# A change to a kernel

A Trainium2 kernel in raw Bass. Each change is traced through the code before it is run; then its result is given, and at the end why.

## The inputs

The reference program's inputs, by name, type and shape:

~~~text
x: float32 [64, 128, 128]
ctx_512: float32 [64, 77, 64]
L0_attn_W_in: float32 [512, 128]
L0_attn_b_in: float32 [512]
L0_attn_W_x: float32 [40, 256]
L0_attn_b_x: float32 [40]
L0_attn_W_dt: float32 [256, 8]
L0_attn_b_dt: float32 [256]
L0_attn_A_log: float32 [256, 16]
L0_attn_D: float32 [256]
L0_attn_W_out: float32 [128, 256]
L0_attn_b_out: float32 [128]
L0_xattn_ln1_g: float32 [128]
L0_xattn_ln1_b: float32 [128]
L0_xattn_ln2_g: float32 [128]
L0_xattn_ln2_b: float32 [128]
L0_xattn_a1_wq: float32 [16, 128, 32]
L0_xattn_a1_wk: float32 [16, 128, 32]
L0_xattn_a1_wv: float32 [16, 128, 32]
L0_xattn_a1_li1_w: float32 [512, 128]
L0_xattn_a1_li1_b: float32 [128]
L0_xattn_a1_lnx_g: float32 [128]
L0_xattn_a1_lnx_b: float32 [128]
L0_xattn_a1_lny_g: float32 [128]
L0_xattn_a1_lny_b: float32 [128]
L0_xattn_a1_ln3_g: float32 [128]
L0_xattn_a1_ln3_b: float32 [128]
L0_xattn_a1_li2_w: float32 [128, 512]
L0_xattn_a1_li2_b: float32 [512]
L0_xattn_a1_li3_w: float32 [512, 128]
L0_xattn_a1_li3_b: float32 [128]
L0_xattn_a2_wq: float32 [16, 128, 32]
L0_xattn_a2_wk: float32 [16, 64, 32]
L0_xattn_a2_wv: float32 [16, 64, 32]
L0_xattn_a2_li1_w: float32 [512, 128]
L0_xattn_a2_li1_b: float32 [128]
L0_xattn_a2_lnx_g: float32 [128]
L0_xattn_a2_lnx_b: float32 [128]
L0_xattn_a2_lny_g: float32 [64]
L0_xattn_a2_lny_b: float32 [64]
L0_xattn_a2_ln3_g: float32 [128]
L0_xattn_a2_ln3_b: float32 [128]
L0_xattn_a2_li2_w: float32 [128, 512]
L0_xattn_a2_li2_b: float32 [512]
L0_xattn_a2_li3_w: float32 [512, 128]
L0_xattn_a2_li3_b: float32 [128]
L0_ffn_W_r: float32 [128, 128]
L0_ffn_W_k: float32 [128, 128]
L0_ffn_W_v: float32 [128, 128]
L0_ffn_mu_r: float32 [128]
L0_ffn_mu_k: float32 [128]
L1_attn_q1_w: float32 [128, 128]
L1_attn_k1_w: float32 [128, 128]
L1_attn_k2_w: float32 [128, 128]
L1_attn_gw_w: float32 [1, 8]
L1_attn_sw_w: float32 [1, 8]
L1_attn_c_proj_w: float32 [128, 128]
L1_xattn_Wq: float32 [128, 128]
L1_xattn_bq: float32 [128]
L1_xattn_Wk: float32 [64, 128]
L1_xattn_bk: float32 [128]
L1_xattn_Wv: float32 [64, 128]
L1_xattn_bv: float32 [128]
L1_xattn_Wo: float32 [128, 128]
L1_xattn_bo: float32 [128]
L1_ffn_centroids: float32 [8, 128]
L1_ffn_gamma: float32 [8, 128]
L1_ffn_beta: float32 [8, 128]
L1_ffn_W1: float32 [8, 512, 128]
L1_ffn_b1: float32 [8, 512]
L1_ffn_W2: float32 [8, 128, 512]
L1_ffn_b2: float32 [8, 128]
~~~

## The kernel

This version passes the check below. Parts that the changes do not touch are left out, as marked.

~~~python
from contextlib import ExitStack
import numpy as np
import concourse.bass as bass
from concourse import mybir
F32 = mybir.dt.float32
BF16 = mybir.dt.bfloat16
ALU = mybir.AluOpType
ACT = mybir.ActivationFunctionType
AX = mybir.AxisListType
T = 128
C = 128
P = 128
GROUP = 4
GT = GROUP * T
EPS = 1e-5
def needed(count):
    return not (isinstance(count, int) and count <= 0)
# ... lines 18 to 35 left out
    def bank(self, name):
        return self.stack.enter_context(self.nc.psum_tensor(f"{self.name}_{name}", [P, 512], F32))
# ... lines 38 to 48 left out
class Weights:
# ... lines 50 to 62 left out
    def view(self, tile, name):
        at, (rows, cols) = self.at[name]
        return tile[0:rows, at : at + cols]
# ... lines 66 to 80 left out
def ssm_phase(nc, env, name, wd, w):
# ... lines 82 to 85 left out
    with Phase(nc, name) as ph:
        wt = ph.sb("wt", [P, w.n])
        V = lambda k: w.view(wt, k)
        ident, w_in, b_in, w_x, b_x, w_dt, b_dt, a_log, d_skip, w_out, bor, pick = (V(k) for k in (
            "ident", "w_in", "b_in", "w_x", "b_x", "w_dt", "b_dt", "a_log", "d_skip", "w_out", "bor", "pick"))
# ... lines 91 to 135 left out
        def lagged(g, p, lag, slot):
            i = g * N + (p - lag)
            if isinstance(i, int) and not 0 <= i < NG * N:
                return None
            return i, (p - lag) % N, slot if p >= lag else 1 - slot
        def first(g):
# ... lines 142 to 167 left out
        def _(pe):
# ... lines 169 to 190 left out
            def step(g, slot, rng, more):
                for p in rng:
# ... lines 193 to 212 left out
                    if p == 2 and not first(g):
# ... lines 214 to 223 left out
        def _(act):
            act.wait_ge(loaded, 16)
            act.activation(nega[:, :], a_log, ACT.Exp).then_inc(setup, 1)
            def head(g, slot, p):
# ... lines 228 to 251 left out
                if p == 12:
# ... lines 253 to 255 left out
                    act.activation(spl[:, :, :], spl[:, :, :], ACT.Exp, scale=-1.0).then_inc(dt_ready, 1)
                    act.wait_ge(dt_ready, g * DT + 2)
                    act.activation(spl[:, :, :], spl[:, :, :], ACT.Ln, bias=1.0).then_inc(dt_ready, 1)
            def step(g, slot, rng, more):
                for p in rng:
                    if now := lagged(g, p, 0, slot):
# ... lines 262 to 270 left out
                        for half in range(2):
                            o = act.activation(
                                dA[:, n % 2, half * GT:(half + 1) * GT].rearrange("p (b t) -> p b t", b=GROUP)[:, :, 1:T],
                                by_batch(delta[:, s, half, :])[:, :, 1:T], ACT.Exp,
# ... lines 275 to 281 left out
        def _(dve):
            dve.wait_ge(loaded, 16)
            dve.tensor_copy(spread[:, :, :], bcast(pick, 2, P)).then_inc(setup, 1)
# ... lines 285 to 295 left out
            def step(g, slot, rng, more):
                for p in rng:
                    if p == 1 and not first(g):
# ... lines 299 to 320 left out
                    if p == 3 and not first(g):
# ... lines 322 to 326 left out
                    if p == 4 and not first(g):
# ... lines 328 to 334 left out
        def _(pool):
# ... lines 336 to 351 left out
                    pool.wait_ge(split, at + 2)
                    pool.sem_inc(mark, 1)
                    for q in (32, 64):
                        o = pool.tensor_copy(parts[q:q + 32, slot, :], rest[q:q + 32, :])
                    o.then_inc(split, 1)
                    pool.wait_ge(split, at + 3)
                    pool.tensor_tensor(rest[64:96, :], rest[64:96, :], parts[64:96, slot, :], ALU.subtract)\
                        .then_inc(split, 1)
                    pool.wait_ge(split, at + 4)
                    pool.sem_inc(mark, 1)
                    pool.tensor_copy(parts[64:96, slot, :], rest[64:96, :]).then_inc(split, 1)
                    pool.wait_ge(split, at + 5)
                if p == 14:
                    pool.wait_ge(dt_ready, (g + 1) * DT)
                    pool.tensor_tensor(dx[:, slot], delta[:, slot], xi[:, slot], ALU.mult).then_inc(dx_ready, 1)
            def step(g, slot, rng, more):
                for p in rng:
                    if now := lagged(g, p, 0, slot):
                        i, n, s = now
                        if n == 0:
                            pool.wait_ge(dx_ready, g + 1)
                        pool.wait_ge(Bs_ready, i + 1)
                        if needed(i - 1):
                            pool.wait_ge(h_ready, i - 1)
                        pool.tensor_tensor(dBx[:, n % 2, :].rearrange("p (a t) -> p a t", a=2), dx[:, s],
                                           bcast(Bs[:, n % 2, :], 1, 2), ALU.mult).then_inc(dBx_ready, 1)
                    if p == 1 and not first(g):
                        pool.tensor_tensor(xr[:, :, :], X[:, bass.ds((g - 1) * GROUP, GROUP), :], by_batch(bor), ALU.add)\
                            .then_inc(xr_ready, 1)
                    if p == 3 and not first(g):
                        pool.wait_ge(vec, g * VEC)
                        pool.sem_inc(mark, 1)
                        inv_std(pool, power[:, :], mv[:, :, :], rstd[:, :], pool_step, (g - 1) * 2)
                    if more:
                        head(g + 1, 1 - slot, p)
            run(pool, head, step)
def wide_attention_phase(nc, env, name, wd, w, kind):
    X, XB, XC, NG = env["X"], env["XB"], env["XC"], env["NG"]
    own = kind == "self"
    D = 32
    HD = 16 * D
    TK = T if own else env["S"]
    CK = C if own else env["CTX"]
    NT = HD // P
    N = NG * GROUP
    SCALE = float(D) ** -0.5
    with Phase(nc, name) as ph:
        wt = ph.sb("wt", [P, w.n])
        V = lambda k: w.view(wt, k)
        ident, wq, wk, wv, wo, bor, gx, bx, gy, by, sel = (V(k) for k in (
            "ident", "wq", "wk", "wv", "wo", "bor", "gx", "bx", "gy", "by", "sel"))
        bias_q, bias_k, bias_v = ph.sb("bias_q", [P, NT]), ph.sb("bias_k", [P, NT]), ph.sb("bias_v", [P, HD])
        pick = ph.sb("pick", [P, 4, P], BF16)
        ident16 = ph.sb("ident16", [P, P], BF16)
        ones = ph.sb("ones", [P, 32])
        xin = ph.sb("xin", [P, GROUP, C])
        xT = ph.sb("xT", [P, GT])
        qT = ph.sb("qT", [P, 2, NT, GT])
        kT = ph.sb("kT", [P, 2, NT, GROUP * TK])
        v = ph.sb("v", [P, 2, GROUP, HD])
        x1b = ph.sb("x1b", [P, 2, GROUP, C])
        stats = ph.sb("stats", [P, 2, GROUP, 6])
        mv = ph.sb("mv", [P, 2, GROUP, 2])
        rstd = ph.sb("rstd", [P, 2, GROUP])
        power = ph.sb("power", [P, GROUP])
        if own:
            y = ph.sb("y", [P, GROUP, C])
            pm = ph.sb("pm", [P, 4, GT])
        else:
            ctx_t = ph.sb("ctx_t", [P, 2, GROUP, CK])
            cT = ph.sb("cT", [P, GROUP * TK])
        nmax = ph.sb("nmax", [P, 4, 4])
        nsplit = ph.sb("nsplit", [P, 4, 32], BF16)
        nmT = ph.sb("nmT", [P, 2, T], BF16)
# ... lines 426 to 433 stand in the diff
        (loaded, bias_mm, folded, power_set, s1_mm, max_ready, split_ready, turn_mm, nmT_ready, s2_mm, exp_ready,
         mask_ready, sum_mm, ln_ready, rinv_ready, pv_mm, oT_ready, out_mm, out_read, vec, pool_step, x1_normed,
         x1_ready, xin_ready, x1b_ready, proj_mm, by_act, by_dve, xc_ready) = (ph.sem(k) for k in (
             "loaded", "bias_mm", "folded", "power_set", "s1_mm", "max_ready", "split_ready", "turn_mm",
             "nmT_ready", "s2_mm", "exp_ready", "mask_ready", "sum_mm", "ln_ready", "rinv_ready", "pv_mm",
             "oT_ready", "out_mm", "out_read", "vec", "pool_step", "x1_normed", "x1_ready", "xin_ready",
             "x1b_ready", "proj_mm", "by_act", "by_dve", "xc_ready"))
        ctx_in = [ph.sem(f"ctx_in{i}") for i in range(2)]
        mark = ph.sem("mark")
        block = ph.block()
        FOLDED = 10
        jobs = [("x", 0, "act")] + ([] if own else [("c", 0, "act")])
        jobs += [("q", j, "act") for j in range(NT)] + [("k", j, "act") for j in range(NT)]
        jobs += [("v", b, "dve") for b in range(GROUP)]
        NJ = len(jobs)
        FIRST = NJ - 3 * NT
        N_ACT = sum(e == "act" for *_, e in jobs)
        N_DVE = NJ - N_ACT
        VEC = 4 * GROUP
        POOL = 5 if own else 4
        def place(n):
            what, i, _ = jobs[n]
            if what == "x":
                return (2, 0) if own else (1, 1)
            if what == "c":
                return (1, 1)
            at = n - FIRST
            order = [(2, 1)] * 4 + [(3, 0)] * 4 + [(3, 1)] * 4 if own else \
                [(2, 0)] * 3 + [(2, 1)] * 3 + [(3, 0)] * 3 + [(3, 1)] * 3
            return order[at]
        def emptied(n, g):
            what, _, e = jobs[n]
            k = sum(x == e for *_, x in jobs[:n]) + 1
            return (by_act, g * N_ACT + k) if e == "act" else (by_dve, g * N_DVE + k)
        def bank_free(n, g):
            if n >= 2:
                return emptied(n - 2, g)
            last = NJ - 1 if (NJ - 1) % 2 == n else NJ - 2
            return emptied(last, g - 1)
        def run(eng, head, step):
            head(0, 0, None, None)
            step(0, 0, range(GROUP), NG > 1)
            if NG > 2:
                with eng.Fori(1, NG - 2, 2) as g:
                    step(g, 1, range(GROUP), True)
                    step(g + 1, 0, range(GROUP), True)
            if NG > 1:
                step(NG - 1, (NG - 1) % 2, range(GROUP), False)
            step(NG, NG % 2, range(GROUP), False)
        def lagged(g, p, lag, slot):
            n = g * GROUP + (p - lag)
            if isinstance(n, int) and not 0 <= n < N:
                return None
            return n, (g if p >= lag else g - 1), (p - lag) % GROUP, slot if p >= lag else 1 - slot
        @block.sync
        def _(sp):
            sp.dma_start(wt[:, :], wd).then_inc(loaded, 16)
            if not own:
                def fetch(g, slot):
                    if needed((g - 1) * NJ):
                        sp.wait_ge(proj_mm, (g - 1) * NJ)
                    sp.dma_start(ctx_t[0:TK, slot], env["ctx"][:, bass.ds(g * GROUP, GROUP), :]).then_inc(ctx_in[slot], 16)
                fetch(0, 0)
                fetch(1, 1)
                if NG > 2:
                    with sp.Fori(2, NG - 1, 2) as g:
                        fetch(g, 0)
                        fetch(g + 1, 1)
        @block.tensor
        def _(pe):
            pe.wait_ge(loaded, 16)
            for j in range(NT):
                pe.matmul(pj[0][:, j:j + 1], wq[:, j * P:(j + 1) * P], bx)
                pe.matmul(pj[0][:, NT + j:NT + j + 1], wk[:, j * P:(j + 1) * P], by)
            pe.matmul(pj[1][:, 0:HD], V("by128"), wv).then_inc(bias_mm, 1)
            pe.wait_ge(folded, FOLDED)
            def job(g, slot, n):
                what, i, _ = jobs[n]
                bank = pj[n % 2]
                free, count = bank_free(n, g)
                if needed(count):
                    pe.wait_ge(free, count)
                if what == "x":
                    pe.wait_ge(xin_ready, g + 1 if own else 2 * g + 1)
                    for b in range(GROUP):
                        mm = pe.transpose(bank[:, b * T:(b + 1) * T], xin[:, b, :], ident)
                elif what == "c":
                    pe.wait_ge(xin_ready, 2 * g + 2)
                    pe.sem_inc(mark, 1)
                    for b in range(GROUP):
                        mm = pe.transpose(bank[0:CK, b * TK:(b + 1) * TK], ctx_t[0:TK, slot, b, :], ident[0:TK, 0:TK])
                elif what == "q":
                    if i == 0:
                        pe.wait_ge(*emptied(0, g))
                    mm = pe.matmul(bank[:, :], wq[:, i * P:(i + 1) * P], xT[:, :])
                elif what == "k":
                    if i == 0 and not own:
                        pe.wait_ge(*emptied(1, g))
                    src = xT[:, :] if own else cT[0:CK, :]
                    mm = pe.matmul(bank[:, 0:GROUP * TK], wk[0:CK, i * P:(i + 1) * P], src)
                else:
                    src = xT[:, i * T:(i + 1) * T] if own else cT[0:CK, i * TK:(i + 1) * TK]
                    mm = pe.matmul(bank[0:TK, 0:HD], src, wv[0:CK, :])
                mm.then_inc(proj_mm, 1)
            def head(g, slot, p, at):
# ... lines 539 to 560 stand in the diff
                for p in rng:
                    if now := lagged(g, p, 0, slot):
                        n, _, b, s = now
                        if b == 0:
# ... lines 565 to 580 stand in the diff
                            .then_inc(turn_mm, 1)
                    if now := lagged(g, p, 4, slot):
                        n, _, b, s = now
                        pe.wait_ge(oT_ready, n + 1)
                        for j in range(NT):
                            mm = pe.matmul(ob[:, 0:C], oT[:, j, :], wo[:, j * C:(j + 1) * C],
                                           start=(j == 0), stop=(j == NT - 1))
# ... lines 588 to 601 stand in the diff
                        n, gv, b, s = now
                        pe.wait_ge(exp_ready, 4 * n + 4)
                        if ahead := lagged(g, p, 1, slot):
                            pe.wait_ge(nmT_ready, ahead[0] + 1)
                        if needed(n):
                            pe.wait_ge(ln_ready, n)
                        for r in range(4):
                            mm = pe.matmul(sb[32 * r:32 * r + 32, :], ones[0:TK, :], pT[0:TK, b % 2, r, :])
                        mm.then_inc(sum_mm, 1)
                        if b == 0:
                            pe.wait_ge(by_dve, (gv + 1) * N_DVE)
                        if own:
                            pe.wait_ge(mask_ready, 4 * n + 4)
                        if needed(n):
                            pe.wait_ge(out_read, n)
                        for j in range(NT):
                            for r in range(4):
                                hd = j * P + 32 * r
                                mm = pe.matmul(ob[32 * r:32 * r + 32, j * T:(j + 1) * T], v[0:TK, s, b, hd:hd + 32],
                                               (pm[0:TK, r] if own else pT[0:TK, b % 2, r])[:, j * T:(j + 1) * T])
                        mm.then_inc(pv_mm, 1)
            run(pe, head, step)
        @block.scalar
        def _(act):
            act.preload_act_table_set("natural_log_exp_and_others")
            act.wait_ge(loaded, 16)
            act.wait_ge(folded, FOLDED)
            def empty(g, slot, n):
                what, i, e = jobs[n]
                if e != "act":
                    return
                bank = pj[n % 2]
                act.wait_ge(proj_mm, g * NJ + n + 1)
                if what == "x":
                    op = act.activation(xT[:, :], bank[:, :], ACT.Identity)
# ... lines 637 to 644 stand in the diff
                op.then_inc(by_act, 1)
            def head(g, slot, p, at):
# ... lines 647 to 674 stand in the diff
                        n, _, b, s = now
                        act.wait_ge(sum_mm, n + 1)
                        if needed(n):
                            act.wait_ge(oT_ready, n)
                        act.activation(rinv[:, :], sb[:, :], ACT.Ln).then_inc(ln_ready, 1)
                        act.wait_ge(ln_ready, n + 1)
                        act.activation(rinv[:, :], rinv[:, :], ACT.Exp, scale=-1.0).then_inc(rinv_ready, 1)
            run(act, head, step)
        @block.vector
        def _(dve):
            dve.wait_ge(loaded, 16)
            dve.tensor_copy(pick[:, :, :], bcast(sel, 2, P)).then_inc(folded, 1)
            dve.tensor_copy(ident16[:, :], ident).then_inc(folded, 1)
            dve.memset(ones[:, :], 1.0).then_inc(folded, 1)
            dve.memset(nsplit[:, :, :], 0.0).then_inc(folded, 1)
            dve.wait_ge(bias_mm, 1)
            dve.tensor_scalar(bias_q[:, :], pj[0][:, 0:NT], SCALE, None, ALU.mult).then_inc(folded, 1)
            dve.tensor_copy(bias_k[:, :], pj[0][:, NT:2 * NT]).then_inc(folded, 1)
            dve.tensor_copy(bias_v[:, :], pj[1][:, 0:HD]).then_inc(folded, 1)
            dve.tensor_scalar(wq, wq, gx, None, ALU.mult).then_inc(folded, 1)
            dve.tensor_scalar(wk, wk, gy, None, ALU.mult).then_inc(folded, 1)
            dve.tensor_scalar(wv, wv, gy, None, ALU.mult).then_inc(folded, 1)
            dve.wait_ge(folded, FOLDED)
            def empty(g, slot, n):
                what, i, e = jobs[n]
                if e != "dve":
                    return
                dve.wait_ge(proj_mm, g * NJ + n + 1)
                if i == 0 and needed((g - 1) * GROUP):
                    dve.wait_ge(pv_mm, (g - 1) * GROUP)
                dve.tensor_tensor(v[0:TK, slot, i, :], pj[n % 2][0:TK, 0:HD], bias_v[0:TK, :], ALU.add)\
                   .then_inc(by_dve, 1)
            def norms(g, slot, k):
                at = lambda b: g * GROUP + b
                if own and k == 0:
                    row_stats(dve, lambda b: X[:, at(b), :], stats[:, 0], mv[:, 0], vec, g * VEC, mark)
                if own and k == 1:
                    dve.wait_ge(pool_step, g * POOL + 2)
                    if needed(g):
                        dve.wait_ge(x1_ready, g)
                    normalise(dve, lambda b: y[:, b, :], lambda b: X[:, at(b), :], mv[:, 0], rstd[:, 0])\
                        .then_inc(x1_normed, 1)
                if own and k == 2:
                    dve.wait_ge(x1_ready, g + 1)
                    row_stats(dve, lambda b: XC[:, at(b), :], stats[:, 1], mv[:, 1], vec, g * VEC + 2 * GROUP, mark)
                if own and k == 3:
                    dve.wait_ge(pool_step, g * POOL + 5)
                    if needed((g - 1) * NJ + 1):
                        dve.wait_ge(proj_mm, (g - 1) * NJ + 1)
                    normalise(dve, lambda b: xin[:, b, :], lambda b: XC[:, at(b), :], mv[:, 1], rstd[:, 1])\
                        .then_inc(xin_ready, 1)
                if not own and k == 0:
                    row_stats(dve, lambda b: XC[:, at(b), :], stats[:, 0], mv[:, 0], vec, g * VEC, mark)
                    dve.wait_ge(ctx_in[slot], 8 * (g - slot) + 16)
                    row_stats(dve, lambda b: ctx_t[0:TK, slot, b, :], stats[0:TK, 1], mv[0:TK, 1], vec,
                              g * VEC + 2 * GROUP, mark)
                if not own and k == 2:
                    dve.wait_ge(pool_step, g * POOL + 4)
                    if needed((g - 1) * NJ + 1):
                        dve.wait_ge(proj_mm, (g - 1) * NJ + 1)
                    normalise(dve, lambda b: xin[:, b, :], lambda b: XC[:, at(b), :], mv[:, 0], rstd[:, 0])\
                        .then_inc(xin_ready, 1)
                    normalise(dve, lambda b: ctx_t[0:TK, slot, b, :], lambda b: ctx_t[0:TK, slot, b, :],
                              mv[0:TK, 1], rstd[0:TK, 1])\
                        .then_inc(xin_ready, 1)
            def head(g, slot, p, at):
                if p is None:
                    for k in range(4):
                        norms(g, slot, k)
                else:
                    if p < 2 and at == 0:
                        norms(g, slot, 2 * p)
                    if p == 0 and at == 1:
                        norms(g, slot, 1)
# ... lines 749 to 758 stand in the diff
                    if now := lagged(g, p, 4, slot):
                        n, _, b, s = now
                        dve.wait_ge(pv_mm, n + 1)
                        dve.wait_ge(rinv_ready, n + 1)
                        if needed(n):
                            dve.wait_ge(out_mm, n)
                        dve.tensor_tensor(oT[:, :, :].rearrange("p j t -> p (j t)"), ob[:, :], rinv[:, :], ALU.mult)\
                            .then_inc(oT_ready, 1)
                    if own and p == 2 and more:
                        norms(g + 1, 1 - slot, 3)
                    if now := lagged(g, p, 0, slot):
# ... lines 770 to 776 stand in the diff
                        dve.wait_ge(x1b_ready, gv + 1)
                        dve.tensor_tensor(XB[:, n, :], ob[:, 0:C], x1b[:, s, b, :], ALU.add).then_inc(out_read, 1)
                    if more:
# ... lines 780 to 786 stand in the diff
                        dve.tensor_copy(nsplit[:, :, 0:4], nmax[:, :, :]).then_inc(split_ready, 1)
                        dve.wait_ge(split_ready, 2 * n + 1)
                        dve.tensor_tensor(nsplit[:, :, 4:8], nmax[:, :, :], nsplit[:, :, 0:4], ALU.subtract)\
                            .then_inc(split_ready, 1)
                    if more:
                        head(g + 1, 1 - slot, p, 1)
            run(dve, head, step)
        @block.gpsimd
        def _(pool):
            pool.memset(power[:, :], -0.5).then_inc(power_set, 1)
            pool.wait_ge(loaded, 16)
            pool.wait_ge(power_set, 1)
            def norms(g, slot, k):
                gb = bass.ds(g * GROUP, GROUP)
                if own and k == 0:
                    pool.wait_ge(vec, g * VEC + 2 * GROUP)
                    pool.sem_inc(mark, 1)
                    inv_std(pool, power[:, :], mv[:, 0], rstd[:, 0], pool_step, g * POOL)
                if own and k == 1:
                    pool.wait_ge(x1_normed, g + 1)
                    pool.tensor_tensor(y[:, :, :], y[:, :, :], by_batch(V("g1r")), ALU.mult).then_inc(pool_step, 1)
                    pool.wait_ge(pool_step, g * POOL + 3)
                    pool.sem_inc(mark, 1)
                    pool.tensor_tensor(XC[:, gb, :], y[:, :, :], by_batch(V("be1r")), ALU.add).then_inc(x1_ready, 1)
                if own and k == 2:
                    pool.wait_ge(vec, (g + 1) * VEC)
                    pool.sem_inc(mark, 1)
                    inv_std(pool, power[:, :], mv[:, 1], rstd[:, 1], pool_step, g * POOL + 3)
                if not own and k == 0:
                    pool.wait_ge(vec, g * VEC + 2 * GROUP)
                    pool.sem_inc(mark, 1)
                    inv_std(pool, power[:, :], mv[:, 0], rstd[:, 0], pool_step, g * POOL)
                    pool.wait_ge(vec, (g + 1) * VEC)
                    pool.sem_inc(mark, 1)
                    inv_std(pool, power[0:TK, :], mv[0:TK, 1], rstd[0:TK, 1], pool_step, g * POOL + 2)
            def head(g, slot, p, at):
                if p is None:
                    for k in range(4):
                        norms(g, slot, k)
                elif p == 0:
                    norms(g, slot, at)
                elif p == 1 and at == 0:
                    norms(g, slot, 2)
            def masked(n, b, pair):
                if pair == 0 and needed(n):
                    pool.wait_ge(pv_mm, n)
                for i in range(2):
                    r = 2 * pair + i
                    pool.wait_ge(exp_ready, 4 * n + r + 1)
                    pool.tensor_tensor(pm[:, r, :].rearrange("p (h t) -> p h t", h=4),
                                       pT[:, b % 2, r, :].rearrange("p (h t) -> p h t", h=4),
                                       bcast(V("mask"), 1, 4), ALU.mult).then_inc(mask_ready, 1)
            def step(g, slot, rng, more):
                for p in rng:
                    if p == 0 and not (isinstance(g, int) and g >= NG):
                        if own:
                            pool.wait_ge(x1_ready, g + 1)
                        if needed((g - 1) * GROUP):
                            pool.wait_ge(out_read, (g - 1) * GROUP)
                        pool.sem_inc(mark, 1)
                        pool.tensor_tensor(x1b[:, slot], XC[:, bass.ds(g * GROUP, GROUP), :], by_batch(bor), ALU.add)\
                            .then_inc(x1b_ready, 1)
                    if own and (now := lagged(g, p, 2, slot)):
                        n, _, b, s = now
                        masked(n, b, 0)
                    if more:
                        head(g + 1, 1 - slot, p, 0)
                    if now := lagged(g, p, 4, slot):
                        n, gv, b, s = now
                        pool.wait_ge(out_read, n + 1)
                        pool.tensor_tensor(XC[:, n, :], XC[:, n, :], XB[:, n, :], ALU.add).then_inc(xc_ready, 1)
                    if own and (now := lagged(g, p, 2, slot)):
                        n, _, b, s = now
                        masked(n, b, 1)
# ... lines 861 to 863 left out
def attention_phase(nc, env, name, wd, w, kind):
# ... lines 865 to 869 left out
    TK = T if own else env["S"]
    CK = C if own else env["CTX"]
    NT = HD // P
    SCALE = float(D) ** -0.5
    with Phase(nc, name) as ph:
        wt = ph.sb("wt", [P, w.n])
        V = lambda k: w.view(wt, k)
# ... lines 877 to 884 left out
        qT = ph.sb("qT", [P, 2, NT, GT])
        kT = ph.sb("kT", [P, 2, NT, GROUP * TK])
# ... lines 887 to 897 left out
        nmax = ph.sb("nmax", [P, 2, 4])
        probs = ph.sb("probs", [P, 4, 4, TK])
        pT = ph.sb("pT", [P, 2, 4, T])
# ... lines 901 to 905 left out
        sp_ = [ph.bank(f"scores{i}") for i in range(2)]
# ... lines 907 to 910 left out
        (loaded, bias_mm, folded, power_set, scores_mm, max_ready, exp_ready, probs_turned, pT_ready,
         pv_mm, rsum_ready, o_ready, o_turned, oT_ready, out_mm, out_read, vec, pool_step, x1_normed, x1_ready, xin_ready, x1b_ready,
         proj_mm, by_act, by_dve, km_ready, xc_ready, x_out) = (ph.sem(k) for k in (
             "loaded", "bias_mm", "folded", "power_set", "scores_mm", "max_ready", "exp_ready",
# ... lines 915 to 956 left out
        def lagged(g, p, lag, slot):
            q = g * QUADS + (p - lag)
            if isinstance(q, int) and not 0 <= q < NG * QUADS:
                return None
            return q, g * GROUP + (p - lag) // 4, (p - lag) % QUADS, slot if p >= lag else 1 - slot
# ... lines 962 to 982 left out
        def _(pe):
# ... lines 984 to 990 left out
            def job(g, slot, n):
# ... lines 992 to 1001 left out
                elif what == "c":
# ... lines 1003 to 1006 left out
                elif what == "q":
# ... lines 1008 to 1010 left out
                elif what == "k":
# ... lines 1012 to 1026 left out
            def step(g, slot, rng, more):
                for p in rng:
                    if now := lagged(g, p, 0, slot):
# ... lines 1030 to 1034 left out
                        if needed(q - 1):
                            pe.wait_ge(exp_ready, q - 1)
                        if narrow:
                            if r == 0:
                                pe.wait_ge(km_ready, n + 1)
                            mm = pe.matmul(sp_[at % 2][:, 0:4 * TK], qT[:, s, 0, b * T:(b + 1) * T],
                                           km[:, b % 2, 4 * r:4 * r + 4, :])
                        else:
                            rows = slice(32 * r, 32 * r + 32)
                            for j in range(4):
                                mm = pe.matmul(sp_[at % 2][:, j * TK:(j + 1) * TK],
                                               qT[rows, s, j, b * T:(b + 1) * T],
                                               kT[rows, s, j, b * TK:(b + 1) * TK])
                        mm.then_inc(scores_mm, 1)
                    if now := lagged(g, p, 2, slot):
                        q, n, at, s = now
                        pe.wait_ge(exp_ready, q + 1)
# ... lines 1052 to 1056 left out
                    if now := lagged(g, p, 3, slot):
# ... lines 1058 to 1063 left out
                        for j in range(4):
                            hd = head_of(r, j) * D
                            mm = pe.matmul(op_[:, hd:hd + D], pT[0:TK, at % 2, j, :], v[0:TK, s, b, hd:hd + D])
# ... lines 1067 to 1086 left out
        def _(act):
            act.wait_ge(loaded, 16)
            act.wait_ge(folded, 1 if narrow else 6)
            def empty(g, slot, n):
# ... lines 1091 to 1097 left out
                elif what == "c":
                    op = act.activation(cT[0:CK, 0, :], bank[0:CK, 0:GROUP * TK], ACT.Identity)
                elif what == "q":
                    op = act.activation(qT[:, slot, i, :], bank[:, :], ACT.Identity, bias=bias_q[:, i:i + 1], scale=SCALE)
                else:
                    op = act.activation(kT[:, slot, i, :], bank[:, 0:GROUP * TK], ACT.Identity, bias=bias_k[:, i:i + 1])
# ... lines 1104 to 1108 left out
            def step(g, slot, rng, more):
                for p in rng:
                    if now := lagged(g, p, 0, slot):
                        q, n, at, s = now
                        b, r = at // 4, at % 4
                        act.wait_ge(max_ready, q + 1)
                        if needed(q - 3):
                            act.wait_ge(probs_turned, q - 3)
                        for j in range(4):
                            h = head_of(r, j)
                            op = act.activation(probs[:, at % 4, j, :], sp_[at % 2][:, j * TK:(j + 1) * TK], ACT.Exp,
                                                bias=nmax[:, at % 2, j:j + 1], accum_out=sums[:, b % 2, h:h + 1])
                        op.then_inc(exp_ready, 1)
# ... lines 1122 to 1132 left out
        def _(dve):
# ... lines 1134 to 1190 left out
            def step(g, slot, rng, more):
                for p in rng:
                    if now := lagged(g, p, 0, slot):
                        q, n, at, s = now
                        dve.wait_ge(scores_mm, q + 1)
                        dve.tensor_reduce(nmax[:, at % 2, :], sp_[at % 2][:, 0:4 * TK].rearrange("p (h t) -> p h t", h=4),
                                          AX.X, ALU.max, negate=True).then_inc(max_ready, 1)
                    if now := lagged(g, p, 2, slot):
# ... lines 1199 to 1203 left out
                        if own:
                            op = dve.tensor_tensor(pT[0:TK, at % 2], src, bcast(V("mask"), 1, 4), ALU.mult)
                        else:
                            op = dve.tensor_copy(pT[0:TK, at % 2], src)
# ... lines 1208 to 1237 left out
        def _(pool):
# ... lines 1239 to 1276 left out
            def block_keys(n, slot, b):
                if needed(4 * (n - 1)):
                    pool.wait_ge(scores_mm, 4 * (n - 1))
                pool.tensor_tensor(km[:, b % 2], bcast(kT[:, slot, 0, b * TK:(b + 1) * TK], 1, H),
# ... lines 1281 to 1284 left out
            def step(g, slot, rng, more):
# ... lines 1286 to 1288 left out
                for p in rng:
                    if narrow and p % 4 == 1 and (now := lagged(g, p, 1, slot)):
# ... lines 1291 to 1294 left out
                        elif more:
# ... lines 1296 to 1308 left out
def mlp_phase(nc, env, name, wd, w, last):
    X, XB, XC, NG = env["X"], env["XB"], env["XC"], env["NG"]
    U = 2
    with Phase(nc, name) as ph:
        wt = ph.sb("wt", [P, w.n])
        V = lambda k: w.view(wt, k)
# ... lines 1315 to 1454 left out
def channel_mix_phase(nc, env, name, wd, w):
    X, NG = env["X"], env["NG"]
    U = 2
    with Phase(nc, name) as ph:
        wt = ph.sb("wt", [P, w.n])
        V = lambda k: w.view(wt, k)
# ... lines 1461 to 1581 left out
def linear_attention_phase(nc, env, name, wd, w):
# ... lines 1583 to 1587 left out
    with Phase(nc, name) as ph:
        wt = ph.sb("wt", [P, w.n])
        V = lambda k: w.view(wt, k)
# ... lines 1591 to 1594 left out
        qT = ph.sb("qT", [P, 2, GT])
        qs = ph.sb("qs", [P, GT])
        qmT = ph.sb("qmT", [P, 2, GT])
        kT = ph.sb("kT", [P, 2, GT])
# ... lines 1599 to 1618 left out
        s1 = [ph.bank(f"s1{i}") for i in range(2)]
        s2 = [ph.bank(f"s2{i}") for i in range(2)]
# ... lines 1621 to 1624 left out
        (loaded, power_set, xc_ready, proj_mm, by_act, by_dve, gate_mm, gate_dve, gate_act, cum_mm, vs_ready,
         zeroed, qh_ready, qmh_ready, s1_mm, a1_ready, s2_mm, a2_ready, o1_mm, o1_ready, e_ready, o2_mm, os_ready,
         os_turned, oT_ready, out_mm, out_read, vec, pool_step, x_out) = (ph.sem(n) for n in (
             "loaded", "power_set", "xc_ready", "proj_mm", "by_act", "by_dve", "gate_mm", "gate_dve", "gate_act",
             "cum_mm", "vs_ready", "zeroed", "qh_ready", "qmh_ready", "s1_mm", "a1_ready", "s2_mm", "a2_ready",
# ... lines 1630 to 1635 left out
        def lagged(g, p, lag, slot):
            q = g * QUADS + (p - lag)
            if isinstance(q, int) and not 0 <= q < NG * QUADS:
                return None
            return q, g * GROUP + (p - lag) // 4, (p - lag) % QUADS, slot if p >= lag else 1 - slot
# ... lines 1641 to 1655 left out
        def _(pe):
            pe.wait_ge(loaded, 16)
            def head(g, slot, p):
# ... lines 1659 to 1674 left out
                if p == 10:
                    pe.wait_ge(by_act, g * ACT_N + 7)
                    n = GROUP * H
                    for b in range(GROUP):
                        pe.matmul(pj[:, b * H:(b + 1) * H], xT[:, b * T:(b + 1) * T], gw)
                        mm = pe.matmul(pj[:, n + b * H:n + (b + 1) * H], kT[:, slot, b * T:(b + 1) * T], sw)
# ... lines 1681 to 1684 left out
            def step(g, slot, rng, more):
                for p in rng:
                    if now := lagged(g, p, 0, slot):
# ... lines 1688 to 1692 left out
                        pe.matmul(s1[at % 2][:, :], kT[:, s, b * T:(b + 1) * T], qh[:, b % 2, 4 * r:4 * r + 4, :])\
                            .then_inc(s1_mm, 1)
                    if now := lagged(g, p, LAG2, slot):
# ... lines 1696 to 1700 left out
                        pe.matmul(s2[at % 2][:, :], k2T[:, s, b * T:(b + 1) * T], qmh[:, b % 2, 4 * r:4 * r + 4, :])\
                            .then_inc(s2_mm, 1)
# ... lines 1703 to 1741 left out
        def _(act):
            act.wait_ge(loaded, 16)
            def head(g, slot, p):
# ... lines 1745 to 1750 left out
                if p == 2:
                    act.wait_ge(proj_mm, g * 4 + 2)
                    act.activation(kT[:, slot, :], pj[:, :], ACT.Identity).then_inc(by_act, 1)
                if p == 7:
                    act.wait_ge(by_dve, g * DVE_N + 1)
                    act.activation(k2a[:, :], k2a[:, :], ACT.Exp).then_inc(by_act, 1)
                    act.wait_ge(by_act, N + 3)
                    act.activation(k2a[:, :], k2a[:, :], ACT.Ln, bias=1.0).then_inc(by_act, 1)
                if p == 8:
                    act.wait_ge(by_act, N + 4)
                    if needed((g - 1) * QUADS):
                        act.wait_ge(s2_mm, (g - 1) * QUADS)
                    act.activation(k2T[:, slot, :], k2a[:, :], ACT.Exp, scale=-1.0).then_inc(by_act, 1)
                    act.wait_ge(proj_mm, g * 4 + 4)
                    act.activation(qT[:, slot, :], pj[:, :], ACT.Identity).then_inc(by_act, 1)
# ... lines 1766 to 1768 left out
                if p == 10:
                    act.wait_ge(gate_dve, g * GD + 2)
                    act.activation(ga[:, :, :], ga[:, :, :], ACT.Exp).then_inc(gate_act, 1)
# ... lines 1772 to 1774 left out
                    act.activation(ga[:, 1, :], ga[:, 1, :], ACT.Exp, scale=-1.0).then_inc(gate_act, 1)
                if p == 12:
                    act.wait_ge(gate_dve, g * GD + 5)
                    act.activation(gc[:, slot, :], gc[:, slot, :], ACT.Exp).then_inc(gate_act, 1)
# ... lines 1779 to 1790 left out
        def _(dve):
            dve.wait_ge(loaded, 16)
            def head(g, slot, p):
# ... lines 1794 to 1800 left out
                if p == 9:
                    dve.wait_ge(by_act, g * ACT_N + 7)
                    dve.scalar_tensor_tensor(qmT[:, slot, :], qT[:, slot, :], 1.0 / float(np.sqrt(D)), qs[:, :],
# ... lines 1804 to 1828 left out
            def step(g, slot, rng, more):
                for p in rng:
                    if now := lagged(g, p, 0, slot):
                        q, n, at, s = now
                        dve.wait_ge(s1_mm, q + 1)
                        if needed(q - 1):
                            dve.wait_ge(o1_mm, q - 1)
                        dve.tensor_tensor(a1[:, at % 2], s1[at % 2][:, :].rearrange("p (h t) -> p h t", h=4),
                                          bcast(tri, 1, 4), ALU.mult).then_inc(a1_ready, 1)
                    if now := lagged(g, p, LAG2, slot):
                        q, n, at, s = now
                        dve.wait_ge(s2_mm, q + 1)
                        if needed(q - 1):
                            dve.wait_ge(o2_mm, q - 1)
                        dve.tensor_tensor(a2[:, at % 2], s2[at % 2][:, :].rearrange("p (h t) -> p h t", h=4),
# ... lines 1844 to 1879 left out
        def _(pool):
# ... lines 1881 to 1885 left out
            def by_head(n, b, slot):
                if needed(4 * (n - 1)):
                    pool.wait_ge(s1_mm, 4 * (n - 1))
                pool.tensor_tensor(qh[:, b % 2], bcast(qT[:, slot, b * T:(b + 1) * T], 1, H), bcast(heads, 2, T),
                                   ALU.mult).then_inc(qh_ready, 1)
            def by_head2(n, b, slot):
                if needed(4 * (n - 1)):
                    pool.wait_ge(s2_mm, 4 * (n - 1))
# ... lines 1894 to 1904 left out
            def step(g, slot, rng, more):
# ... lines 1906 to 1908 left out
                for p in rng:
# ... lines 1910 to 1914 left out
                    if p % 4 == 1 and (now := lagged(g, p, 1, slot)):
# ... lines 1916 to 1919 left out
                        elif more:
# ... lines 1921 to 1929 left out
def experts_phase(nc, env, name, wd, w, out):
# ... lines 1931 to 1933 left out
    with Phase(nc, name) as ph:
        wt = ph.sb("wt", [P, w.n])
        V = lambda k: w.view(wt, k)
# ... lines 1937 to 2013 left out
        def _(pe):
# ... lines 2015 to 2051 left out
            def second(i, k):
# ... lines 2053 to 2063 left out
            def step(g, slot, more):
                pe.wait_ge(zT_ready, g + 1)
                for e in range(E):
# ... lines 2067 to 2076 left out
                    if e or not (isinstance(g, int) and g == 0):
                        second(i - 1, (e - 1) % E)
                    if more:
                        head_part(g + 1, 1 - slot, e)
            def tail(g, slot):
                second(g * E + E - 1, E - 1)
# ... lines 2083 to 2120 left out
        def _(dve):
# ... lines 2122 to 2186 left out
            def step(g, slot, more):
                for e in range(E):
# ... lines 2189 to 2200 left out
                    elif not (isinstance(g, int) and g == 0):
# ... lines 2202 to 2237 left out
def decoder_kernel(nc, dram, weights, NB, S, CTX, E, out, phases=PHASES):
# ... lines 2239 to 2268 left out
def rows(v, times=1):
# ... lines 2270 to 2273 left out
def lay_out_weights(i):
# ... lines 2275 to 2294 left out
    w.add("bor", rows(a("b_out"), GROUP))
    w.add("pick", (at[:96, None] % 32 == np.arange(32)[None, :]).astype(np.float32))
    for kind, k in (("self", "a1_"), ("cross", "a2_")):
# ... lines 2298 to 2305 left out
        w.add("bor", rows(a("li1_b"), GROUP))
# ... lines 2307 to 2312 left out
        if kind == "self":
            w.add("g1r", rows(f["L0_xattn_ln1_g"], GROUP))
            w.add("be1r", rows(f["L0_xattn_ln1_b"], GROUP))
# ... lines 2316 to 2321 left out
        m.add("b3r", rows(a("li3_b"), GROUP))
        m.add("g3", a("ln3_g")[:, None])
        m.add("be3", a("ln3_b")[:, None])
        if kind == "self":
            m.add("g2r", rows(f["L0_xattn_ln2_g"], GROUP))
            m.add("be2r", rows(f["L0_xattn_ln2_b"], GROUP))
# ... lines 2328 to 2362 left out
    w.add("bor", rows(a("bo"), GROUP))
    w.add("bq", a("bq")[:, None])
    w.add("bk", a("bk")[:, None])
    w.add("bvr", rows(a("bv")))
# ... lines 2367 to 2369 left out
    E, F, _ = a("W1").shape
# ... lines 2371 to 2378 left out
    w.add("rank", rows(np.arange(E, 0, -1).astype(np.float32)))
# ... lines 2380 to 2405 left out
~~~

## The check

Each version is built for the chip and then run in the instruction-level simulator with its race detector on. The run must end, and the outputs must be finite and agree with the reference within bounds. A version can fail by a data race, a semaphore race, a deadlock, NaN or inf, wrong values, a read of memory that it has not written, or a refusal by the build. The simulator fills memory that was never written with NaN and refuses most reads of bytes that still belong to an earlier tile.

## Change 1, to the kernel above

~~~diff
--- before.py
+++ after.py
@@ -426,8 +426,7 @@
         pT = ph.sb("pT", [P, 2, 4, GT])
         rinv = ph.sb("rinv", [P, GT])
         oT = ph.sb("oT", [P, NT, T])
-        s1 = [ph.bank(f"first{i}") for i in range(2)]
-        s2 = [ph.bank(f"second{i}") for i in range(2)]
+        sc = [ph.bank(f"scores{r}") for r in range(4)]
         ob = ph.bank("out")
         sb = ph.bank("sums")
         pj = [ph.bank(f"proj{i}") for i in range(2)]
@@ -539,22 +538,22 @@
                 for n in range(NJ):
                     if p is None or place(n) == (p, at):
                         job(g, slot, n)
-            def first_scores(n, b, s, pair):
+            def first_scores(n, b, s):
                 for j in range(NT):
-                    for i in range(2):
-                        rows = slice(32 * (2 * pair + i), 32 * (2 * pair + i) + 32)
-                        mm = pe.matmul(s1[i][:, j * TK:(j + 1) * TK], qT[rows, s, j, b * T:(b + 1) * T],
+                    for r in range(4):
+                        rows = slice(32 * r, 32 * r + 32)
+                        mm = pe.matmul(sc[r][:, j * TK:(j + 1) * TK], qT[rows, s, j, b * T:(b + 1) * T],
                                        kT[rows, s, j, b * TK:(b + 1) * TK])
                 mm.then_inc(s1_mm, 1)
-            def second_scores(n, b, s, pair):
+            def second_scores(n, b, s):
                 for j in range(NT):
-                    for i in range(2):
-                        rows = slice(32 * (2 * pair + i), 32 * (2 * pair + i) + 32)
-                        pe.matmul(s2[i][0:TK, j * T:(j + 1) * T], pick[rows, j, 0:TK], nmT[rows, b % 2, :],
+                    for r in range(4):
+                        rows = slice(32 * r, 32 * r + 32)
+                        pe.matmul(sc[r][0:TK, j * T:(j + 1) * T], pick[rows, j, 0:TK], nmT[rows, b % 2, :],
                                   start=True, stop=False)
-                    for i in range(2):
-                        rows = slice(32 * (2 * pair + i), 32 * (2 * pair + i) + 32)
-                        mm = pe.matmul(s2[i][0:TK, j * T:(j + 1) * T], kT[rows, s, j, b * TK:(b + 1) * TK],
+                    for r in range(4):
+                        rows = slice(32 * r, 32 * r + 32)
+                        mm = pe.matmul(sc[r][0:TK, j * T:(j + 1) * T], kT[rows, s, j, b * TK:(b + 1) * TK],
                                        qT[rows, s, j, b * T:(b + 1) * T], start=False, stop=True)
                 mm.then_inc(s2_mm, 1)
             def step(g, slot, rng, more):
@@ -565,16 +564,14 @@
                             pe.wait_ge(by_act, (g + 1) * N_ACT)
                         if needed(4 * n):
                             pe.wait_ge(max_ready, 4 * n)
-                        first_scores(n, b, s, 0)
-                    if now := lagged(g, p, 2, slot):
-                        n, _, b, s = now
-                        pe.wait_ge(nmT_ready, n + 1)
-                        if needed(4 * n):
-                            pe.wait_ge(exp_ready, 4 * n)
-                        second_scores(n, b, s, 0)
+                        if needed(4 * (n - 2)):
+                            pe.wait_ge(exp_ready, 4 * (n - 2))
+                        first_scores(n, b, s)
                     if now := lagged(g, p, 1, slot):
                         n, _, b, s = now
                         pe.wait_ge(split_ready, 2 * (n + 1))
+                        if needed(n):
+                            pe.wait_ge(nmT_ready, n)
                         if needed(n - 2):
                             pe.wait_ge(ln_ready, n - 2)
                         pe.matmul(sb[:, 0:T], nsplit[:, :, :].rearrange("p r c -> p (r c)"), ident16[:, :])\
@@ -588,14 +585,14 @@
                         mm.then_inc(out_mm, 1)
                     if more:
                         head(g + 1, 1 - slot, p, 0)
-                    if now := lagged(g, p, 0, slot):
-                        n, _, b, s = now
-                        pe.wait_ge(max_ready, 4 * n + 2)
-                        first_scores(n, b, s, 1)
                     if now := lagged(g, p, 2, slot):
                         n, _, b, s = now
-                        pe.wait_ge(exp_ready, 4 * n + 2)
-                        second_scores(n, b, s, 1)
+                        pe.wait_ge(nmT_ready, n + 1)
+                        if ahead := lagged(g, p, 0, slot):
+                            pe.wait_ge(max_ready, 4 * (ahead[0] + 1))
+                        elif needed(4 * n):
+                            pe.wait_ge(exp_ready, 4 * n)
+                        second_scores(n, b, s)
                     if more:
                         head(g + 1, 1 - slot, p, 1)
                     if now := lagged(g, p, 3, slot):
@@ -637,8 +634,8 @@
                 elif what == "c":
                     op = act.activation(cT[0:CK, :], bank[0:CK, 0:GROUP * TK], ACT.Identity)
                 elif what == "q":
-                    if i == 0 and needed((g - 1) * 2 * GROUP):
-                        act.wait_ge(s2_mm, (g - 1) * 2 * GROUP)
+                    if i == 0 and needed((g - 1) * GROUP):
+                        act.wait_ge(s2_mm, (g - 1) * GROUP)
                     op = act.activation(qT[:, slot, i, :], bank[:, :], ACT.Identity, bias=bias_q[:, i:i + 1], scale=SCALE)
                 else:
                     op = act.activation(kT[:, slot, i, :], bank[:, 0:GROUP * TK], ACT.Identity, bias=bias_k[:, i:i + 1])
@@ -647,28 +644,25 @@
                 for n in range(NJ):
                     if p is None or place(n) == (p, at):
                         empty(g, slot, n)
-            def probabilities(n, b, pair):
-                act.wait_ge(s2_mm, 2 * n + pair + 1)
+            def probabilities(n, b):
+                act.wait_ge(s2_mm, n + 1)
                 if needed(n - 1):
                     act.wait_ge(pv_mm, n - 1)
-                for i in range(2):
-                    act.activation(pT[0:TK, b % 2, 2 * pair + i, :], s2[i][0:TK, :], ACT.Exp).then_inc(exp_ready, 1)
+                for r in range(4):
+                    act.activation(pT[0:TK, b % 2, r, :], sc[r][0:TK, :], ACT.Exp).then_inc(exp_ready, 1)
             def step(g, slot, rng, more):
                 for p in rng:
-                    if now := lagged(g, p, 2, slot):
-                        n, _, b, s = now
-                        probabilities(n, b, 0)
                     if now := lagged(g, p, 1, slot):
                         n, _, b, s = now
                         act.wait_ge(turn_mm, n + 1)
-                        if needed(2 * (n - 1)):
-                            act.wait_ge(s2_mm, 2 * (n - 1))
+                        if needed(n - 1):
+                            act.wait_ge(s2_mm, n - 1)
                         act.activation(nmT[:, b % 2, :], sb[:, 0:T], ACT.Copy).then_inc(nmT_ready, 1)
                     if more:
                         head(g + 1, 1 - slot, p, 0)
                     if now := lagged(g, p, 2, slot):
                         n, _, b, s = now
-                        probabilities(n, b, 1)
+                        probabilities(n, b)
                     if more:
                         head(g + 1, 1 - slot, p, 1)
                     if now := lagged(g, p, 3, slot):
@@ -749,10 +743,10 @@
                 for n in range(NJ):
                     if p is None or place(n) == (p, at):
                         empty(g, slot, n)
-            def maxima(n, pair):
-                dve.wait_ge(s1_mm, 2 * n + pair + 1)
-                for i in range(2):
-                    dve.tensor_reduce(nmax[:, 2 * pair + i, :], s1[i][:, 0:4 * TK].rearrange("p (h t) -> p h t", h=4),
+            def maxima(n):
+                dve.wait_ge(s1_mm, n + 1)
+                for r in range(4):
+                    dve.tensor_reduce(nmax[:, r, :], sc[r][:, 0:4 * TK].rearrange("p (h t) -> p h t", h=4),
                                       AX.X, ALU.max, negate=True).then_inc(max_ready, 1)
             def step(g, slot, rng, more):
                 for p in rng:
@@ -770,7 +764,7 @@
                         n, _, b, s = now
                         if needed(2 * n):
                             dve.wait_ge(split_ready, 2 * n)
-                        maxima(n, 0)
+                        maxima(n)
                     if now := lagged(g, p, 4, slot):
                         n, gv, b, s = now
                         dve.wait_ge(out_mm, n + 1)
@@ -780,7 +774,6 @@
                         head(g + 1, 1 - slot, p, 0)
                     if now := lagged(g, p, 0, slot):
                         n, _, b, s = now
-                        maxima(n, 1)
                         dve.wait_ge(max_ready, 4 * n + 4)
                         if needed(n):
                             dve.wait_ge(turn_mm, n)
~~~

### Trace

1. The hunks, in order.
   - Banks: `s1[2]` and `s2[2]` become `sc[4]`, named `scores0..3`.
   - Tensor helpers: `first_scores` and `second_scores` do all four row groups, into `sc[r]`, with one `s1_mm` or `s2_mm` increment each.
   - Tensor step: the first scores gain `exp_ready` 4(n-2). The early second-score block goes. The turn gains `nmT_ready` n. The second scores come after `head(...,0)` with `nmT_ready` n+1 and either `max_ready` 4(ahead+1) or `exp_ready` 4n.
   - Scalar: the qT guard becomes `(g - 1) * GROUP`; `probabilities` runs once per block, after head 0; the nmT guard becomes `s2_mm` n-1.
   - Vector: `maxima(n)` does four reductions before the XB add; the second call goes.

2. PSUM space. Before: 2+2+1+1+2 = 8 banks. After: `sc` 4, `ob`, `sb`, `pj` 2, again 8, which is what a partition has. A first-score row holds 4*TK columns and a second-score row 4*T = 512, so each fits one 2 KiB bank. The space closes.

3. Row tiles. The Trainium skill's PSUM page says that different row tiles must not write one bank at once. Group r uses rows 32r to 32r+31 and writes only `sc[r]`; `pick[rows...]`, `kT[rows...]` and `qT[rows...]` share those rows. So each bank meets one row tile.

4. Accumulation. In `second_scores`, for each j, bank `sc[r]` gets the pick matmul with `start=True` and then the kT matmul with `start=False`; j+1 starts only afterwards. Could the start of j+1 clear a group still open? Group j in that bank is already stopped, and its data stay. Only bits are cleared.

5. Reuse of `sc` on the tensor queue. With n the lag-0 block, iteration n issues first(n), turn(n-1), out(n-4), head 0, second(n-2), head 1, sums and pv of n-3.
   - n=0: first(0), no wait. n=1: `max_ready` 4. n=2: `max_ready` 8, and `exp_ready` 0 is skipped; then second(0) waits `max_ready` 12, so the maxima of block 2 have been read.
   - n=3: first(3) waits `exp_ready` 4, so exp(0) is done; second(1) waits `max_ready` 16.
   - Middle, n=10: the bank last held second(7). Its exps bring `exp_ready` to 32 = 4(10-2). This matches.
   - Last: in `step(NG, ...)`, lag 0 yields None. At p=0, second(N-2) takes the `elif`, `exp_ready` 4(N-2), which is exp(N-3), the previous tenant. The maxima of N-1 were awaited by second(N-3). At p=1, second(N-1) waits 4(N-1).
   Every overwrite therefore follows its reader.

6. Readers of `sc`. `maxima(n)` waits `s1_mm` n+1 and there is one increment per block, so the count fits. `probabilities(n)` waits `s2_mm` n+1, likewise. Each increment sits on the last matmul; the skill's TensorE page states that matmuls complete in program order, so earlier row groups are done. Could exp and the reductions meet in a bank? first(n) follows exp(n-3), and second(n-2) follows all maxima of n; the readers alternate through the tensor writes.

7. The `sb` bank. The removed early second-score block carried a wait on nmT. Does turn(m) now overwrite `sb` before nmT(m-1) is read? The line `pe.wait_ge(nmT_ready, n)` closes it: turn(1) waits 1. `ln_ready` m-2 covers sums(m-3), the last sums issued before turn(m). sums(n-3) still waits `nmT_ready` ahead+1.

8. SBUF reuse.
   - `nmT[:, b % 2]`: block m replaces m-2. `s2_mm` m-1 means second(m-2) is done. For m=2 the wait is 1, second(0). Correct.
   - `pT[..., b % 2]`: `pv_mm` n-1 means pv(n-2) is done; pv follows sums in the queue, and waits on `mask_ready` for the pool's reads.
   - `qT` and `kT`: filling group G waits `s2_mm` (G-1)*4, so all seconds through group G-2, the slot's last tenant, are done; their firsts precede them. k jobs follow q0 on the scalar queue.
   - `nmax`: `split_ready` 2n precedes all four reductions of block n.

9. Is there a circular wait in a middle iteration n? The scalar queue runs nmT(n-1), head 0, exp(n-2), head 1, Ln(n-3). The vector queue runs oT(n-4), perhaps norms 3, maxima(n), XB(n-4), head 0, split(n), head 1.
   - first(n) needs max(n-1) and exp(n-3), both of iteration n-1. turn(n-1) needs split(n-1) and nmT(n-2), also older.
   - out(n-4) needs oT(n-4), first on the vector queue, which needs pv(n-4) and rinv(n-4), older.
   - second(n-2) needs nmT(n-1), first on the scalar queue, and max(n), which stands before the vector's head 0.
   - Does a head-0 projection need anything after second(n-2)? Own k jobs at (3,0) are emptied in scalar head 0, before exp. Cross v0 at (3,0) is emptied in vector head 0, after maxima(n) and XB(n-4), both of which need only issued matmuls.
   - Own q jobs at (2,1) are emptied after exp(n-2), and those transposes and matmuls follow second(n-2) too.

10. The pool, since exp of rows 0 and 1 now comes later. `masked(n-2, 0)` waits pv(n-3), at the end of tensor iteration n, and exp(n-2). pv(n-3) needs `mask_ready` of n-3 and `out_read` for XB(n-4), neither behind this pool step. Pool head 0 at p=0 feeds vector `norms(...,1)`, which lies in vector head 1, after split(n); no tensor work of that iteration waits for it. Vector norms 2 at p=1 needs `x1_ready` from the earlier pool iteration. Norms 3 at p=2 needs pool head 0 of p=1, which needs pv(n-4) and exp(n-3), both iteration n-1. Every edge goes backward or down a queue, with no cycle. Pool lines 861 to 863 are left out and unchanged.

11. Semaphores. `s1_mm` and `s2_mm` come only from the tensor queue, `exp_ready` only from scalar, `max_ready` only from vector. All visible uses of the halved counts were converted: `maxima`, `probabilities`, the nmT guard, the qT guard. Unconverted waits, `max_ready` 4n+4, `exp_ready` 4n+4 and `exp_ready` 4n+r+1, still fit four increments a block. Old totals remain the totals.

12. Weighing: no fault was found. The riskiest new access is first(n) overwriting `sc` after second(n-3), closed by `pe.wait_ge(exp_ready, 4 * (n - 2))`, with second(n-2) closed by `max_ready` 4(ahead+1). A pass is forecast.

Verdict before the run: it passes the check (chance of passing: 92 in 100).

### Result

The version passed the check. It also gave the right result on a Trainium2 chip.

## Why change 1 passed

A near version failed with a data race:

~~~text
PsumBankConflict: PSUM bank conflict (core 0): PE WRITE(self_sums) and the earlier Activation READ(self_sums) both use PSUM bank 5, partitions 0-31, and nothing orders them: the earlier instruction is Activation instruction #939 and engine PE is only synchronized with Activation instructions through #938.
Prior Instruction I-4595 : ACT Activation wait:S[self_turn_mm]>=1 out=[dt.bfloat16@self_nmT_set:[[256, 128], [1, 128]]] in=[dt.float32@self_sums_set:[[512, 128], [1, 128]], 0, 1, 0] func=ActivationFunctionType.Copy  update:S[self_nmT_ready]++1
[cut]
~~~

From that version to this one:

~~~diff
--- before.py
+++ after.py
@@ -571,4 +571,6 @@
                         n, _, b, s = now
                         pe.wait_ge(split_ready, 2 * (n + 1))
+                        if needed(n):
+                            pe.wait_ge(nmT_ready, n)
                         if needed(n - 2):
                             pe.wait_ge(ln_ready, n - 2)
~~~

The version holds. Its most exposed place is bank `sb`: turn(m) overwrites `sb[:, 0:T]`, which scalar nmT(m-1) reads with `act.activation(nmT[:, b % 2, :], sb[:, 0:T], ACT.Copy)`.

Before the change, the early `second_scores(n, b, s, 0)` block stood ahead of the turn. When turn(m) was due, it handled block m-1 and waited `nmT_ready` m. The change moves that wait behind the turn. The added `pe.wait_ge(nmT_ready, n)` under `if needed(n)` restores the same count directly.

The near version lacks only that line. Its message names the pair: a PE write of `self_sums` against Activation #939, which waits `self_turn_mm` >= 1 and increments `self_nmT_ready`. That reader is nmT(0), so the writer is likely turn(1). At that point `needed(n - 2)` skips `ln_ready`, first(2) skips `exp_ready`, and no sums have been issued, so PE is ordered only through #938.

From iteration 3 to N-1, first(n) waits for exp(n-3), which follows nmT(n-2) on the scalar queue, and turn(N-1), which has no first ahead of it, follows the `nmT_ready` wait of sums(N-4), so likely only turn(1) was exposed. The rule comes from the message. The Trainium skill's PSUM page agrees that two engines must be kept apart by bank and quadrant.

The `sc` banks hold through `exp_ready` 4(n-2) before first(n), and `max_ready` 4(ahead+1) before second(n-2).

The trace in hindsight. The forecast was right. Step 7 decided it, finding the `sb` risk and its closing line; the near run confirms that line is needed.

Step 9 has three false statements. "second(n-2) needs nmT(n-1)": `nmT_ready` n+1 for block n-2 is n-1, which is nmT(n-2). "both of which need only issued matmuls": the XB add also waits `x1b_ready` gv+1, and the maxima follow `split_ready` 2n. "those transposes" at (2,1): own place (2,1) holds only the four q jobs; the x transposes are at (2,0). None of these makes a cycle. Step 5's "first(0), no wait" holds for the bank only: with `b == 0`, first(0) waits `by_act` N_ACT.

Step 10's `x1_ready` claim rests on the pool's left-out lines, which likely call head 1. The simulator result settles its deadlock question for the run made; the chip result was separately right.

To carry over. When a block that is moved later on a queue carried a wait, check each instruction it used to precede for a bank reuse that relied on that wait, above all in the first trips, where `needed(...)` skips the other waits.
